# A change to a kernel

A Trainium2 kernel in Tile. Each change is traced through the code before it is run; then its result is given, and at the end why.

## The inputs

From the reference program:

~~~python
kernel_name = 'mk_conv_preact_d4_conv_nchw128_4a3cc7'
~~~

The reference program's inputs, by name, type and shape:

~~~text
x: float32 [8, 128, 64, 64]
L0_conv_conv_w: float32 [64, 64, 3, 3]
L0_conv_conv_b: float32 [64]
L0_conv_expand_w: float32 [64, 128]
L0_conv_concat_w: float32 [128, 64]
L0_conv_concat_b: float32 [64]
L0_conv_ln_g: float32 [64]
L0_conv_ln_b: float32 [64]
L0_conv_in_w: float32 [64, 256]
L0_conv_in_b: float32 [256]
L0_conv_conv1d_w: float32 [3, 128]
L0_conv_conv1d_b: float32 [128]
L0_conv_xproj_w: float32 [128, 36]
L0_conv_dt_w: float32 [4, 128]
L0_conv_dt_b: float32 [128]
L0_conv_A_log: float32 [128, 16]
L0_conv_D_ssm: float32 [128]
L0_conv_out_w: float32 [128, 64]
L0_conv_out_b: float32 [64]
L1_conv_w_down: float32 [128, 128, 9]
L1_conv_w_up: float32 [128, 128, 9]
L1_conv_w_right: float32 [128, 128, 9]
L1_conv_w_left: float32 [128, 128, 9]
L2_conv_w1: float32 [128, 128, 5, 1]
L2_conv_w3: float32 [128, 1, 3, 1]
L2_conv_w4: float32 [128, 3, 1, 8]
L3_conv_offset_w: float32 [27, 128, 3, 3]
L3_conv_offset_b: float32 [27]
L3_conv_dcn_w: float32 [128, 128, 3, 3]
L3_conv_dcn_b: float32 [128]
L3_conv_gamma: float32 [128]
L3_conv_beta: float32 [128]
~~~

## The kernel

This version passes the check below. Parts that the changes do not touch are left out, as marked.

~~~python
from contextlib import ExitStack
import numpy as np
import concourse.bass as bass
import concourse.tile as tile
from concourse import mybir
from concourse._compat import with_exitstack
from concourse.masks import make_identity
F32 = mybir.dt.float32
I32 = mybir.dt.int32
AF = mybir.ActivationFunctionType
ALU = mybir.AluOpType
PSUM = bass.MemoryType.PSUM
DRAM = bass.MemoryType.DRAM
P = 128
B, C, H, W = 8, 128, 64, 64
HW = H * W
NB2 = B // 2
GC, D, DI, N, R, KC = 64, 64, 128, 16, 4, 3
T = 512
TR = T // W
NCH = HW // T
KK = 9
SIDE = H + 3
DEEP = H + 4
NT = HW // P
@with_exitstack
def conv_preact_kernel(ctx: ExitStack, tc: tile.TileContext, a: dict, out: bass.AP):
    nc = tc.nc
    x_in = a["x"].rearrange("b c h w -> b c (h w)")
    y_out = out.rearrange("b c h w -> b c (h w)")
    const = ctx.enter_context(tc.tile_pool(name="const", bufs=1))
    dram = ctx.enter_context(tc.tile_pool(name="dram", bufs=1, space=DRAM))
    ident = const.tile([P, P], F32, name="ident")
    make_identity(nc, ident)
# ... lines 35 to 37 left out
    nc.gpsimd.affine_select(
        out=gview, in_=gview, pattern=[[-4, 32], [0, 4]], compare_op=ALU.is_ge,
        fill=0.0, base=0, channel_multiplier=1,
    )
    nc.gpsimd.affine_select(
        out=gview, in_=gview, pattern=[[4, 32], [0, 4]], compare_op=ALU.is_ge,
        fill=0.0, base=3, channel_multiplier=-1,
# ... lines 45 to 47 left out
    x1d = [dram.tile([C, HW], F32, name=f"x1d{b}") for b in range(B)]
    x2d = [dram.tile([C, HW], F32, name=f"x2d{b}") for b in range(B)]
    od = [dram.tile([C, HW], F32, name=f"od{b}") for b in range(B)]
    x3d = [dram.tile([C, HW], F32, name=f"x3d{b}") for b in range(B)]
    tables = [dram.tile([SIDE * DEEP, 2 * C], F32, name=f"table{b}") for b in range(B)]
    norm1 = const.tile([P, B, 2], F32, name="norm1")
    layer0(tc, a, ident, gmat, x_in, x1d, norm1)
    norm2 = {}
    with tc.tile_pool(name="x", bufs=1) as xp, tc.tile_pool(name="l1", bufs=2) as w2, tc.tile_pool(
        name="l1ps", bufs=4, space=PSUM
    ) as pp, tc.manual_schedule():
        X = [xp.tile([P, HW, NB2], F32, name=f"X{i}") for i in range(2)]
        for i in range(2):
            run(load_x(tc, w2, x1d, norm1, X[i], i))
        run(propagate(tc, a, w2, pp, X))
        for b in range(B):
            st = w2.tile([P, NCH, 6], F32, name="st2")
            run(residual(tc, w2, x1d, x2d, X[b // NB2], b, st))
            norm2[b] = group_norm(tc, w2, pp, gmat, eps, st, "ps_gn")
            keep = const.tile([P, 2], F32, name=f"norm2_{b}")
            for i in range(2):
                nc.vector.tensor_copy(keep[:, i : i + 1], norm2[b][i])
            norm2[b] = keep[:, 0:1], keep[:, 1:2]
    st = const.tile([P, B * NCH, 6], F32, name="bn_st")
    with tc.tile_pool(name="l2w", bufs=1) as wp, tc.tile_pool(name="l2", bufs=2) as w2, tc.tile_pool(
        name="l3", bufs=2) as w3, tc.tile_pool(name="l2ps", bufs=2, space=PSUM) as p2, tc.tile_pool(
        name="l3ps", bufs=3, space=PSUM
    ) as p3, tc.manual_schedule():
        two = Layer2(tc, a, ident, gmat, eps, x2d, x3d, tables, norm2, wp, w2, p2)
        three = Layer3(tc, a, ident, tables, od, st, wp, w3, p3)
        plans = {}
        for b in range(B):
            for when, what in two.plan(b).items():
                plans.setdefault(b * two.TICKS + when, []).extend(what)
        for n in range(min(plans), (B + 1) * two.TICKS):
            b, i = n // two.TICKS - 1, n % two.TICKS
            if b >= 0:
                three.tick(b, i, two.done[b])
            for f in plans.pop(n, ()):
                f()
        while three.late:
            three.tick()
    finish(tc, a, eps, od, x3d, y_out, st, const)
def layer0(tc, a, ident, gmat, x_in, x1d, norm1):
    nc = tc.nc
    CH = 2 * T
    CR = CH // W
    NCK = HW // CH
# ... lines 96 to 105 stand in the diff
                nc.sync.dma_start(t[sl], src)
            return t
        ALL, LO, HI = slice(0, P), slice(0, 64), slice(64, P)
        both = lambda src: ((LO, src), (HI, src))
        expand_t = load("expand_t", [P, D], (ALL, a["expand_t"]))
        concat_w = load("concat_w", [P, D], (ALL, a["concat_w"]))
        in_w = load("in_w", [P, 2 * DI], *both(a["in_w"]))
        xproj_w = load("xproj_w", [DI, R + 2 * N], (ALL, a["xproj_w"]))
        xdt_t = load("xdt_t", [R, DI], (slice(0, R), a["xdt_t"]))
        dt_w = load("dt_w", [R, DI], (slice(0, R), a["dt_w"]))
        concat_b = load("concat_b", [P, 1], *both(a["concat_b"]))
        ln_g = load("ln_g", [P, 1], *both(a["ln_g"]))
        ln_b = load("ln_b", [P, 1], *both(a["ln_b"]))
        in_b = load("in_b", [DI, 2], (ALL, a["in_b"]))
        c1_w = load("c1_w", [DI, KC], (ALL, a["conv1d_w"]))
        c1_rows = load("c1_rows", [P, KC * DI], (ALL, a["conv1d_rows"].to_broadcast([P, KC * DI])))
# ... lines 122 to 132 stand in the diff
            eps = wp.tile([P, 1], F32, name="eps0")
            nc.gpsimd.memset(eps, 1e-5)
            def ps_g(name):
                return pg.tile([P, T], F32, tag="g", name=name)
            avg = wp.tile([P, P], F32, name="avg")
            nc.gpsimd.memset(avg, 0.0)
            nc.gpsimd.memset(avg[LO, 0:D], 1.0 / D)
            nc.gpsimd.memset(avg[HI, D:P], 1.0 / D)
            ps = ps_g("ps_ec")
            nc.tensor.matmul(ps[LO, 0:D], lhsT=expand_t, rhs=concat_w, start=True, stop=True)
            ec = wp.tile([D, D], F32, name="ec")
            nc.vector.tensor_copy(ec, ps[LO, 0:D])
            row = wp.tile([D, 1], F32, name="row")
            nc.vector.reduce_sum(row, ec, axis=mybir.AxisListType.X)
            nc.vector.tensor_scalar_mul(row, row, -1.0 / D)
            ecc = wp.tile([D, D], F32, name="ecc")
            nc.vector.tensor_scalar_add(ecc, ec, row)
            ps = ps_g("ps_cb")
            nc.tensor.matmul(ps[:, 0:1], lhsT=avg, rhs=concat_b, start=True, stop=True)
            cbc = wp.tile([P, 1], F32, name="cbc")
            nc.vector.tensor_sub(cbc, concat_b, ps[:, 0:1])
            ps = ps_g("ps_ib")
            for i in range(2):
                nc.tensor.matmul(
                    ps[:, i : i + 1], lhsT=in_w[LO, i * DI : (i + 1) * DI], rhs=ln_b[LO], start=True, stop=True
                )
            nc.vector.tensor_add(in_b, in_b, ps[:, 0:2])
            nc.vector.tensor_scalar_mul(in_w, in_w, ln_g)
            w_k = wp.tile([P, KC, DI], F32, name="w_k")
            nc.vector.tensor_mul(
                w_k, c1_rows.rearrange("p (k i) -> p k i", i=DI), in_w[:, 0:DI].unsqueeze(1).to_broadcast([P, KC, DI])
            )
            b_xc = wp.tile([DI, KC], F32, name="b_xc")
            nc.vector.tensor_copy(b_xc[:, 0:1], c1_w[:, 2:3])
            for i in (1, 2):
                nc.vector.tensor_add(b_xc[:, i : i + 1], b_xc[:, i - 1 : i], c1_w[:, 2 - i : 3 - i])
            nc.vector.tensor_scalar(b_xc, b_xc, in_b[:, 0:1], c1_b, ALU.mult, ALU.add)
            ps = ps_g("ps_dt")
# ... lines 171 to 204 stand in the diff
                nc.tensor.matmul(ps[:, 0:1], lhsT=gmat, rhs=mv[:, 0:1], start=True, stop=True)
                nc.vector.tensor_copy(gm, ps[:, 0:1])
                dm = w2.tile([P, 3], F32, name=f"{name}_dm")
                nc.vector.tensor_sub(dm[:, 0:1], mv[:, 0:1], gm)
                nc.vector.scalar_tensor_tensor(
                    dm[:, 1:2], dm[:, 0:1], dm[:, 0:1], mv[:, 1:2], ALU.mult, ALU.add
                )
                ps = ps_g("ps_gv")
                nc.tensor.matmul(ps[:, 0:1], lhsT=gmat, rhs=dm[:, 1:2], start=True, stop=True)
                nc.vector.tensor_copy(dm[:, 2:3], ps[:, 0:1])
                return dm[:, 2:3]
            total = B * NCK
            norm0 = {}
            S = {}
            events = {}
            variances = []
            def logs(halves):
                for e, ln in halves:
                    nc.scalar.activation(ln, e, AF.Ln, bias=1.0)
                for v, _ in variances:
                    nc.scalar.activation(v, v, AF.Ln, bias=eps)
                nc.scalar.preload_act_table_set("exp_and_others")
                for v, rs in variances:
                    nc.scalar.activation(rs, v, AF.Exp, scale=-0.5)
                variances.clear()
            def at(when, what):
# ... lines 231 to 236 stand in the diff
                    at_next = lambda: nc.vector.bn_stats(st[:, i, :], xs)
                    return at_next
# ... lines 239 to 253 stand in the diff
                t0 = 16 * c
# ... lines 255 to 281 stand in the diff
                    nc.scalar.copy(s["sq"], ps)
                    variances.append((s["sq"], s["sq"]))
                def t_norm():
                    q = s["q"] = w2.tile([P, KC - 1 + T], F32, name="q")
                    if g == 0:
                        nc.gpsimd.memset(q[LO, 0 : KC - 1], 0.0)
                    nc.gpsimd.tensor_mul(q[:, KC - 1 :], s["tc"], s["sq"])
                def t_edge():
                    q = s["q"]
# ... lines 291 to 320 stand in the diff
                        s["rv"] = w2.tile([DI, 2, T], F32, name="rv", bufs=1)
                    ps = ps_g("ps_v")
                    nc.tensor.matmul(ps, lhsT=w_dt, rhs=s["xc"][:, h], start=True, stop=True)
                    nc.scalar.activation(s["e"][:, h], ps, AF.Abs, bias=dt_b)
                    nc.scalar.activation(s["rv"][:, h], ps, AF.Relu, bias=dt_b)
                def v_exp():
                    nc.scalar.activation(s["e"], s["e"], AF.Exp, scale=-1.0)
                def v_log():
                    s["ln"] = w2.tile([DI, 2, T], F32, name="ln", bufs=1)
# ... lines 330 to 359 stand in the diff
                        s["ps_c"] = ps_g("ps_c")
                        s["res"] = w2.tile([P, 2, T], F32, name="res")
                    for k in ks:
                        dy, dx = k // 3 - 1, k % 3 - 1
                        for h, sl in enumerate((HI, LO)):
                            q0 = r0 + 8 * h
                            o0, o1 = max(0, -(q0 + dy)), min(TR, H - q0 - dy)
                            c0, c1 = max(0, -dx), min(W, W - dx)
                            nc.tensor.matmul(
                                s["ps_c"].rearrange("p (r w) -> p r w", w=W)[sl, o0:o1, c0:c1],
                                lhsT=conv[HI, k, :],
                                rhs=s["xn"][HI, 1 + 8 * h + o0 + dy : 1 + 8 * h + o1 + dy, c0 + dx : c1 + dx],
                                start=(k == 4), stop=(k == taps[-1]),
                            )
                    if taps[-1] in ks:
                        for h, sl in enumerate((HI, LO)):
                            nc.scalar.activation(
# ... lines 377 to 389 stand in the diff
                    res = res.rearrange("p h t -> p (h t)")
                    nc.gpsimd.tensor_add(res, res, xr)
                    nc.sync.dma_start(x1d[b][:, g * CH : (g + 1) * CH], res)
                def out_stats():
                    if g == 0:
                        s["st"] = w2.tile([P, 8, 6], F32, name="st1")
                    else:
                        s["st"] = S[c - 1]["st"]
                    for h in range(2):
                        nc.vector.bn_stats(s["st"][:, 2 * g + h, :], s["res"][:, h])
                def out_norm():
                    mv = w2.tile([P, 2], F32, name="mv1")
                    nc.vector.bn_aggr(mv, s["st"].rearrange("p a s -> p (a s)"))
# ... lines 403 to 506 stand in the diff
                    step_decay(i + 2)
                if 0 <= i < n_steps:
                    step_scan(i)
                if 0 <= i - 1 < n_steps:
# ... lines 511 to 518 stand in the diff
        pass
def load_x(tc, pool, x1d, norm1, X, group):
    nc = tc.nc
    E = 2 * T
    for i in range(NB2):
        b = group * NB2 + i
        gm, rs = norm1[:, b, 0:1], norm1[:, b, 1:2]
        shift = pool.tile([P, 1], F32, name="shift")
        nc.vector.scalar_tensor_tensor(shift, gm, -1.0, rs, ALU.mult, ALU.mult)
        for s in range(0, HW, E):
            x = pool.tile([P, E], F32, name="x1_in", bufs=4)
            nc.sync.dma_start(x, x1d[b][:, s : s + E])
            nc.scalar.activation(X[:, s : s + E, i], x, AF.Identity, bias=shift, scale=rs)
        yield
def propagate(tc, a, wp, psum, X):
    nc = tc.nc
    K, PAD = 9, 4
    for name in ("w_down", "w_up", "w_right", "w_left"):
        w = wp.tile([P, K, P], F32, tag="w_dir", name=name, bufs=2)
        nc.sync.dma_start(w, a[name])
        if name in ("w_down", "w_up"):
            views = [v.rearrange("p (h w) b -> p h w b", w=W) for v in X]
        else:
            views = [v.rearrange("p (h w) b -> p w h b", w=W) for v in X]
        reverse = name in ("w_up", "w_left")
        for s in range(1, H):
            cur = H - 1 - s if reverse else s
            prev = cur + 1 if reverse else cur - 1
            for v in views:
                ps = psum.tile([P, W, NB2], F32, name="ps_l1")
                for k in [PAD] + [k for k in range(K) if k != PAD]:
                    c0, c1 = max(0, PAD - k), min(W, W + PAD - k)
                    nc.tensor.matmul(
                        ps[:, c0:c1, :],
                        lhsT=w[:, k, :],
                        rhs=v[:, prev, c0 + k - PAD : c1 + k - PAD, :],
                        start=(k == PAD),
                        stop=(k == K - 1),
                    )
                nc.vector.scalar_tensor_tensor(v[:, cur], ps, 0.0, v[:, cur], ALU.max, ALU.add)
                yield
def group_norm(tc, pool, psum, gmat, eps, st, tag):
    nc = tc.nc
    mv = pool.tile([P, 2], F32, name="gn_mv")
    nc.vector.bn_aggr(mv, st.rearrange("p a s -> p (a s)"))
    ps = psum.tile([P, T], F32, tag=tag, name="gn_ps")
    nc.tensor.matmul(ps[:, 0:1], lhsT=gmat, rhs=mv[:, 0:1], start=True, stop=True)
    n = pool.tile([P, 4], F32, name="gn", bufs=4)
    gm, rs, shift, dm = (n[:, i : i + 1] for i in range(4))
    nc.vector.tensor_copy(gm, ps[:, 0:1])
    nc.vector.tensor_sub(dm, mv[:, 0:1], gm)
    nc.vector.scalar_tensor_tensor(rs, dm, dm, mv[:, 1:2], ALU.mult, ALU.add)
    nc.tensor.matmul(ps[:, 1:2], lhsT=gmat, rhs=rs, start=True, stop=True)
    nc.scalar.activation(rs, ps[:, 1:2], AF.Sqrt, bias=eps)
    nc.vector.reciprocal(rs, rs)
    nc.vector.scalar_tensor_tensor(shift, gm, -1.0, rs, ALU.mult, ALU.mult)
    return rs, shift
def residual(tc, pool, x1d, x2d, X, b, st):
    nc = tc.nc
    for g in range(NCH):
        s = slice(g * T, (g + 1) * T)
# ... lines 580 to 584 left out
        nc.vector.bn_stats(st[:, g, :], x2)
        yield
class Layer2:
    TICKS = 96
    def __init__(self, tc, a, ident, gmat, eps, x2d, x3d, tables, norm2, wp, w2, pp):
        self.tc, self.ident, self.gmat, self.eps = tc, ident, gmat, eps
        self.x2d, self.x3d, self.tables, self.norm2 = x2d, x3d, tables, norm2
        self.w2, self.pp = w2, pp
# ... lines 593 to 600 left out
        for k in range(3):
            nc.vector.tensor_copy(
                self.w4[:, k, :].rearrange("p (i g) -> p i g", g=8),
                w4s[:, k, :].unsqueeze(1).to_broadcast([P, 16, 8]),
# ... lines 605 to 613 left out
        for half in range(2):
            sl = slice(half * 64, half * 64 + 64)
            nc.gpsimd.iota(
                base_i[sl, :, :, :, 0], pattern=[[2, NT], [1, 3], [0, 3]],
                base=half - 1, channel_multiplier=0,
            )
            nc.gpsimd.iota(
                base_i[sl, :, :, :, 1], pattern=[[0, NT], [0, 3], [1, 3]],
                base=-1, channel_multiplier=1,
            )
        self.base = wp.tile([P, NT, 2 * KK], F32, name="base")
        nc.vector.tensor_copy(self.base, base_i.rearrange("p t i j c -> p t (i j c)"))
        zero = wp.tile([DEEP, 4, C], F32, name="zero")
        nc.vector.memset(zero, 0.0)
        for b in range(B):
            tab = tables[b].rearrange("(x y) (s c) -> x y s c", y=DEEP, c=C)
# ... lines 630 to 633 left out
        self.x3h = wp.tile([P, H // 2 + 2, W], F32, name="x3h")
        nc.vector.memset(self.x3h, 0.0)
        edge = wp.tile([P, 1], F32, name="edge")
        nc.vector.tensor_add(edge, ident[:, W - 1 : W], ident[:, P - 1 : P])
        self.inside = wp.tile([P, 1], F32, name="inside")
        nc.vector.tensor_scalar(self.inside, edge, -1.0, 1.0, ALU.mult, ALU.add)
        self.done = {}
    def plan(self, b):
        nc, w2, pp = self.nc, self.w2, self.pp
        events = {}
        def at(when, f, *args):
            events.setdefault(when, []).append(lambda: f(*args))
        rows = lambda ap: ap.rearrange("p (r w) -> p r w", w=W)
        x2_rows, x3_rows = rows(self.x2d[b]), rows(self.x3d[b])
        S = {}
        def x2_load(g):
            lo, hi = max(0, g * TR - 1), min(H, g * TR + TR + 3)
            S["x2", g] = w2.tile([P, TR + 4, W], F32, name="x2", bufs=3)
            at_ = lo - (g * TR - 1)
            nc.sync.dma_start(S["x2", g][:, at_ : at_ + hi - lo, :], x2_rows[:, lo:hi, :])
            S["in", g] = lo, hi, at_
        def x2_norm(g):
            rs, shift = self.norm2[b]
            lo, hi, at_ = S["in", g]
            S["xn", g] = w2.tile([P, TR + 4, W], F32, name="xn2")
            sl = slice(at_, at_ + hi - lo)
            nc.scalar.activation(S["xn", g][:, sl, :], S["x2", g][:, sl, :], AF.Identity, bias=shift, scale=rs)
        def t1_product(g):
            r0 = g * TR
            first, last = (r0 + 1 if g else 0), min(H, r0 + TR + 1)
            t1 = S["t1", g] = w2.tile([P, TR + 2, W], F32, name="t1")
            if g == 0:
                nc.vector.memset(t1[:, 0, :], 0.0)
            else:
                nc.scalar.copy(t1[:, 0:2, :], S["t1", g - 1][:, TR : TR + 2, :])
            if last < r0 + TR + 1:
                nc.vector.memset(t1[:, TR + 1, :], 0.0)
            for a0, a1 in ([(0, 1)] if g == 0 else []) + [(r0 + 1, last)]:
                ps = pp.tile([P, TR, W], F32, tag="l2a", name="ps_t1")
                for k in (2, 0, 1, 3, 4):
# ... lines 674 to 676 left out
                    i0 = k - 2 - (r0 - 1)
                    nc.tensor.matmul(
                        ps[:, o0 - a0 : o1 - a0, :],
                        lhsT=self.w1[:, k, :],
                        rhs=S["xn", g][:, i0 + o0 : i0 + o1, :],
# ... lines 682 to 684 left out
                nc.scalar.copy(t1[:, a0 - r0 + 1 : a1 - r0 + 1, :], ps[:, 0 : a1 - a0, :])
        def t4_product(g):
            ps = S["t4", g] = pp.tile([P, TR, W], F32, tag="l2b", name="ps_t4", bufs=1)
            for k in (1, 0, 2):
                dx = 2 * (k - 1)
                c0, c1 = max(0, -dx), min(W, W - dx)
                nc.tensor.matmul(
                    ps[:, :, c0:c1],
                    lhsT=self.w4[:, k, :],
                    rhs=S["xn", g][:, 1 : 1 + TR, c0 + dx : c1 + dx],
# ... lines 695 to 697 left out
        def t3_start(g):
            acc = S["acc", g] = pp.tile([P, TR, W], F32, tag="l2a", name="ps_t3")
            nc.scalar.activation(acc, S["t1", g][:, 0:TR, :], AF.Identity, scale=self.w3[:, 0:1])
        def t3_gate(g):
            acc, t1, t4 = S["acc", g], S["t1", g], S["t4", g]
            nc.vector.scalar_tensor_tensor(acc, t1[:, 1 : 1 + TR, :], self.w3[:, 1:2], acc, ALU.mult, ALU.add)
            t3 = w2.tile([P, TR, W], F32, name="t3")
            nc.vector.scalar_tensor_tensor(t3, t1[:, 2 : 2 + TR, :], self.w3[:, 2:3], acc, ALU.mult, ALU.add)
# ... lines 706 to 709 left out
        def x3_stats(g):
            if g == 0:
                S["st"] = w2.tile([P, NCH, 6], F32, name="st3")
            nc.vector.bn_stats(S["st"][:, g, :], S["x3", g])
        def x3_norm_stats():
            S["n3"] = group_norm(self.tc, w2, pp, self.gmat, self.eps, S["st"], "l2a")
        HR = H // 2
        def x3_load(u):
            r0 = u * HR
            lo, hi = max(0, r0 - 1), min(H, r0 + HR + 1)
            S["x3h"] = self.x3h
            S["at"] = slice(lo - (r0 - 1), hi - (r0 - 1))
            nc.sync.dma_start(S["x3h"][:, S["at"], :], x3_rows[:, lo:hi, :])
        def x3_norm():
            rs, shift = S["n3"]
            v = S["x3h"][:, S["at"], :]
            nc.scalar.activation(v, v, AF.Identity, bias=shift, scale=rs)
        def tokens(u, g, slot):
            tab = self.tables[b].rearrange("(x y) (s c) -> x y s c", y=DEEP, c=C)
            x3 = S["x3h"].rearrange("p r w -> p (r w)")
            ps = pp.tile([P, 4, P], F32, tag="l2a", name="ps_tok")
            for j in range(4):
                at_ = (1 + 2 * (4 * g + j)) * W + slot
                nc.tensor.transpose(ps[:, j, :], x3[:, at_ : at_ + P], self.ident)
            if slot == 0:
                S["tok"] = w2.tile([P, 4, 2, C], F32, name="tok")
                nc.scalar.copy(S["tok"][:, :, 0, :], ps)
                return
            tok = S["tok"]
            nc.scalar.activation(tok[:, :, 1, :], ps, AF.Identity, scale=self.inside)
            for r in range(2):
                y0 = 2 + u * HR + 8 * g + r
                lo = r * W
                nc.sync.dma_start(
                    tab[2 : 2 + W, y0 : y0 + 7 : 2, :, :].rearrange("x y s c -> x y (s c)"),
                    tok[lo : lo + W].rearrange("p y s c -> p y (s c)"),
                )
                nc.sync.dma_start(tab[1:2, y0 : y0 + 7 : 2, 1, :], tok[lo : lo + 1, :, 0, :])
        def offsets(ks, u):
            if 4 in ks:
                S["off"] = pp.tile([P, TR, W], F32, tag="l2b", name="ps_off", bufs=1)
            for k in ks:
                dy, dx = k // 3 - 1, k % 3 - 1
                c0, c1 = max(0, -dx), min(W, W - dx)
                for j in range(4):
                    r0 = u * HR + j * TR
# ... lines 756 to 782 left out
        def positions():
# ... lines 784 to 786 left out
            S["mask"] = w2.tile([P, NT, KK], F32, name="mask", bufs=1)
# ... lines 788 to 805 left out
        def weights(dy):
            lo, hi = S["up"], S["pos"]
# ... lines 808 to 840 left out
class Layer3:
# ... lines 842 to 844 left out
        self.ident, self.tables, self.od, self.st = ident, tables, od, st
        self.w2, self.pp = w2, pp
# ... lines 847 to 882 left out
        ps = self.pp.tile([P, self.G3, P], F32, name="ps_s")
# ... lines 884 to 894 left out
        ps = self.pp.tile([P, N2], F32, name="ps_o", bufs=1)
# ... lines 896 to 900 left out
    def bias(self, b, t0, ps):
# ... lines 902 to 905 left out
        self.nc.scalar.activation(o, ps, AF.Identity, bias=self.dcn_b)
# ... lines 907 to 917 left out
def finish(tc, a, eps, od, x3d, y_out, st, wp):
# ... lines 919 to 924 left out
    mv = wp.tile([P, 2], F32, name="bn_mv")
# ... lines 926 to 930 left out
    with tc.tile_pool(name="l3e", bufs=4) as ep:
# ... lines 932 to 994 left out
~~~

## The check

Each version is built for the chip and then run in the instruction-level simulator with its race detector on. The run must end, and the outputs must be finite and agree with the reference within bounds. A version can fail by a data race, a semaphore race, a deadlock, NaN or inf, wrong values, a read of memory that it has not written, or a refusal by the build. The simulator fills memory that was never written with NaN and refuses most reads of bytes that still belong to an earlier tile. Tile gives a tile its slot at its first write; tiles of one tag take their slots in the order in which the code first writes them, while other ready work may be reordered; a deadlock over slots is found when the kernel is built. The race detector takes semaphore waits and drains, with what follows from them, as order. Queue order serves between TensorE's matmuls and transposes, except in the row-tile case below; on another engine it does not order a compute instruction's write after an earlier compute instruction's read, whatever the distance. It also counts as data races, when nothing orders them, two engines on one PSUM bank and 32-partition quadrant, reads included; two matmuls from different row tiles of one tiling mode into one bank and quadrant; and two Pool instructions in which different Q7 cores both read or both write the same 16 partitions, the cores being counted from each operand's start partition. A wait on an engine's compute instruction covers its earlier compute instructions. Most reads of SBUF or PSUM bytes last written under another tensor's name are refused, padding included.

## Change 1, to the kernel above

~~~diff
--- before.py
+++ after.py
@@ -96,10 +96,9 @@
     with ExitStack() as ctx:
         wp = ctx.enter_context(tc.tile_pool(name="l0w", bufs=1))
         w2 = ctx.enter_context(tc.tile_pool(name="l0", bufs=2))
-        pu = ctx.enter_context(tc.tile_pool(name="l0u", bufs=2, space=PSUM))
-        pdt = ctx.enter_context(tc.tile_pool(name="l0dt", bufs=1, space=PSUM))
+        pu = ctx.enter_context(tc.tile_pool(name="l0u", bufs=1, space=PSUM))
         py = ctx.enter_context(tc.tile_pool(name="l0y", bufs=1, space=PSUM))
-        pg = ctx.enter_context(tc.tile_pool(name="l0g", bufs=1, space=PSUM))
+        pg = ctx.enter_context(tc.tile_pool(name="l0g", bufs=2, space=PSUM))
         def load(name, shape, *parts):
             t = wp.tile(shape, F32, name=name)
             for sl, src in parts:
@@ -122,11 +121,16 @@
         c1_b = load("c1_b", [DI, 1], (ALL, a["conv1d_b"]))
         dt_b = load("dt_b", [DI, 1], (ALL, a["dt_b"]))
         d_ssm = load("d_ssm", [DI, 1], (ALL, a["D_ssm"]))
-        a_neg = load("a_neg", [DI, N], (ALL, a["A_log"]))
         conv = load("conv", [P, 9, GC], (HI, a["conv_w"]))
         out_w = load("out_w", [DI, D], (ALL, a["out_w"]))
         out_b = load("out_b", [P, 1], *both(a["out_b"]))
         conv_b = load("conv_b", [P, 1], *both(a["conv_b"]))
+        where_d = lambda q: 32 * (q % 4) + 16 * (q // 4)
+        a_neg = wp.tile([P, 8, 2], F32, name="a_neg")
+        for q in range(8):
+            d0 = where_d(q)
+            for k in range(2):
+                nc.sync.dma_start(a_neg[:, q, k : k + 1], a["A_log"][d0 : d0 + 16, 8 * k : 8 * k + 8].unsqueeze(2))
         with tc.manual_schedule():
             nc.scalar.preload_act_table_set("exp_and_others")
             nc.vector.tensor_add(out_b, out_b, concat_b)
@@ -171,34 +175,24 @@
             nc.tensor.matmul(ps[:, 0:DI], lhsT=xdt_t, rhs=dt_w, start=True, stop=True)
             w_dt = wp.tile([DI, DI], F32, name="w_dt")
             nc.vector.tensor_copy(w_dt, ps[:, 0:DI])
-            w_bc = wp.tile([DI, 2, 8, N], F32, name="w_bc")
+            w_bc = wp.tile([DI, 2, 2, 16, 8], F32, name="w_bc")
             for i in range(2):
-                nc.vector.tensor_copy(
-                    w_bc[:, i], xproj_w[:, R + i * N : R + (i + 1) * N].unsqueeze(1).to_broadcast([DI, 8, N])
-                )
+                for k in range(2):
+                    r0 = R + i * N + 8 * k
+                    nc.vector.tensor_copy(
+                        w_bc[:, i, k], xproj_w[:, r0 : r0 + 8].unsqueeze(1).to_broadcast([DI, 16, 8])
+                    )
             nc.scalar.activation(a_neg, a_neg, AF.Exp)
             nc.vector.tensor_scalar_mul(a_neg, a_neg, -1.0)
-            quad = wp.tile([P, 32], F32, name="quad")
-            nc.vector.tensor_copy(quad, ident[:, 0:32])
-            for j in range(1, 4):
-                nc.vector.tensor_add(quad, quad, ident[:, 32 * j : 32 * j + 32])
-            m_u = wp.tile([P, 4, 8, N], F32, name="m_u")
-            nc.vector.tensor_copy(
-                m_u, quad.rearrange("p (r d) -> p r d", d=8).unsqueeze(3).to_broadcast([P, 4, 8, N])
-            )
-            m_dt = wp.tile([P, 4, 8, N], F32, name="m_dt")
-            nc.vector.tensor_mul(
-                m_dt, m_u, a_neg.unsqueeze(1).unsqueeze(1).to_broadcast([P, 4, 8, N])
-            )
-            m_y = wp.tile([P, 4, 32], F32, name="m_y")
+            m_y = wp.tile([P, 2, 32], F32, name="m_y")
             nc.gpsimd.memset(m_y, 1.0)
             nc.gpsimd.affine_select(
-                out=m_y, in_=m_y, pattern=[[128, 4], [-16, 32]], compare_op=ALU.is_ge,
+                out=m_y, in_=m_y, pattern=[[128, 2], [-8, 32]], compare_op=ALU.is_ge,
                 fill=0.0, base=0, channel_multiplier=1,
             )
             nc.gpsimd.affine_select(
-                out=m_y, in_=m_y, pattern=[[-128, 4], [16, 32]], compare_op=ALU.is_ge,
-                fill=0.0, base=15, channel_multiplier=-1,
+                out=m_y, in_=m_y, pattern=[[-128, 2], [8, 32]], compare_op=ALU.is_ge,
+                fill=0.0, base=7, channel_multiplier=-1,
             )
             def norm_product(mv, gm, name):
                 ps = ps_g("ps_gn")
@@ -231,6 +225,7 @@
                 events.setdefault(when, []).append(what)
             def plan_stats(b, t0):
                 st = w2.tile([P, 8, 6], F32, name="st0")
+                n0 = norm0[b] = {}
                 def part(i):
                     xs = w2.tile([P, T], F32, name="x_st")
                     nc.sync.dma_start(xs, x_in[b][:, i * T : (i + 1) * T])
@@ -239,15 +234,28 @@
                 def done():
                     mv = w2.tile([P, 2], F32, name="mv0")
                     nc.vector.bn_aggr(mv, st.rearrange("p a s -> p (a s)"))
-                    gm = w2.tile([P, 1], F32, name="gm0")
-                    rs = w2.tile([P, 1], F32, name="rs0")
-                    variances.append((norm_product(mv, gm, "n0"), rs))
-                    norm0[b] = gm, rs
+                    n0["gm"] = w2.tile([P, 1], F32, name="gm0")
+                    n0["rs"] = w2.tile([P, 1], F32, name="rs0")
+                    variances.append((norm_product(mv, n0["gm"], "n0"), n0["rs"]))
+                def fold():
+                    gm, rs = n0["gm"], n0["rs"]
+                    n0["shift"] = w2.tile([P, 1], F32, name="shift0")
+                    nc.vector.scalar_tensor_tensor(n0["shift"], gm, -1.0, rs, ALU.mult, ALU.mult)
+                    for name, w, bias in (("ecc", ecc, cbc), ("ec", ec, out_b)):
+                        own = n0[name] = w2.tile([D, 2, D], F32, name=f"{name}_b")
+                        nc.vector.tensor_scalar_mul(own, w.unsqueeze(1).to_broadcast([D, 2, D]), rs[LO])
+                        ps = ps_g("ps_fold")
+                        nc.tensor.matmul(
+                            ps[:, 0:1], lhsT=own.rearrange("p i d -> p (i d)"), rhs=gm[LO], start=True, stop=True
+                        )
+                        n0[name, "b"] = w2.tile([P, 1], F32, name=f"{name}_bias")
+                        nc.vector.tensor_sub(n0[name, "b"], bias, ps[:, 0:1])
                 for i in range(8):
                     box = {}
                     at(t0 + 2 * i, lambda i=i, box=box: box.update(f=part(i)))
                     at(t0 + 2 * i + 3, lambda box=box: box["f"]())
                 at(t0 + 20, done)
+                at(t0 + 37, fold)
             def plan_chunk(c):
                 b, g = c // NCK, c % NCK
                 r0 = g * CR
@@ -255,27 +263,19 @@
                 s = S[c] = {}
                 lo, hi = max(0, r0 - 1), min(H, r0 + CR + 1)
                 first = lo - (r0 - 1)
-                n_rows = hi - lo
+                rows = slice(first, first + hi - lo)
                 def load_x():
-                    s["xr"] = w2.tile([P, CR + 2, W], F32, name="xr", bufs=4)
-                    nc.sync.dma_start(
-                        s["xr"][:, first : first + n_rows, :], x_in[b].rearrange("p (r w) -> p r w", w=W)[:, lo:hi, :]
-                    )
-                def normalize():
-                    gm, rs = norm0[b]
-                    s["xn"] = w2.tile([P, CR + 2, W], F32, name="xn", bufs=4)
-                    sl = slice(first, first + n_rows)
-                    nc.vector.tensor_scalar(s["xn"][:, sl, :], s["xr"][:, sl, :], gm, rs, ALU.subtract, ALU.mult)
-                def half_x(h, rows=LO):
-                    return s["xn"][rows, 1 + 8 * h : 9 + 8 * h, :].rearrange("p r w -> p (r w)")
+                    s["xf"] = w2.tile([D, 2, T], F32, name="xf")
+                    nc.sync.dma_start(s["xf"], x_in[b][LO, g * CH : (g + 1) * CH].rearrange("p (h t) -> p h t", h=2))
                 def t_product():
+                    n0 = norm0[b]
                     ps = ps_g("ps_t")
                     for h, sl in enumerate((LO, HI)):
-                        nc.tensor.matmul(ps[sl, :], lhsT=ecc, rhs=half_x(h), start=True, stop=True)
-                    s["tc"] = w2.tile([P, T], F32, name="tcen")
-                    s["sq"] = w2.tile([P, T], F32, name="sq")
-                    nc.scalar.activation(s["sq"], ps, AF.Square, bias=cbc)
-                    nc.scalar.activation(s["tc"], ps, AF.Identity, bias=cbc)
+                        nc.tensor.matmul(ps[sl, :], lhsT=n0["ecc"][:, 0, :], rhs=s["xf"][:, h], start=True, stop=True)
+                    s["tc"] = w2.tile([P, T], F32, name="tcen", bufs=1)
+                    s["sq"] = w2.tile([P, T], F32, name="sq", bufs=1)
+                    nc.scalar.activation(s["sq"], ps, AF.Square, bias=n0["ecc", "b"])
+                    nc.scalar.activation(s["tc"], ps, AF.Identity, bias=n0["ecc", "b"])
                 def t_var():
                     ps = ps_g("ps_var")
                     nc.tensor.matmul(ps, lhsT=avg, rhs=s["sq"], start=True, stop=True)
@@ -291,30 +291,31 @@
                     if g:
                         nc.scalar.copy(q[LO, 0 : KC - 1], S[c - 1]["q"][HI, T:])
                     nc.scalar.copy(q[HI, 0 : KC - 1], q[LO, T:])
-                def xs_product(h):
-                    q, sl = s["q"], (LO, HI)[h]
-                    if h == 0:
-                        s["xz"] = w2.tile([DI, 4, T], F32, name="xz", bufs=1)
-                    ps = ps_g("ps_x")
+                def xs_product():
+                    q = s["q"]
+                    s["act"] = w2.tile([DI, 4, T], F32, name="act", bufs=3)
+                    s["xc"], s["zs"] = s["act"][:, 0:2], s["act"][:, 2:4]
+                    ps = [ps_g("ps_x") for _ in range(2)]
                     for k in range(KC):
-                        nc.tensor.matmul(
-                            ps, lhsT=w_k[sl, k, :], rhs=q[sl, k : k + T], start=(k == 0), stop=(k == KC - 1)
-                        )
-                    edge = KC - 1 if g == 0 and h == 0 else 0
-                    x = s["xz"][:, h]
-                    nc.scalar.activation(x[:, edge:], ps[:, edge:], AF.Identity, bias=b_xc[:, 2:3])
-                    for i in range(edge):
-                        nc.scalar.activation(x[:, i : i + 1], ps[:, i : i + 1], AF.Identity, bias=b_xc[:, i : i + 1])
-                def z_product(h):
-                    q, sl = s["q"], (LO, HI)[h]
-                    ps = ps_g("ps_z")
-                    nc.tensor.matmul(ps, lhsT=in_w[sl, DI:], rhs=q[sl, KC - 1 :], start=True, stop=True)
-                    nc.scalar.activation(s["xz"][:, 2 + h], ps, AF.Identity, bias=in_b[:, 1:2])
-                def silu():
-                    act = w2.tile([DI, 4, T], F32, name="act", bufs=3)
-                    nc.scalar.activation(act, s["xz"], AF.Silu)
+                        for h, sl in enumerate((LO, HI)):
+                            nc.tensor.matmul(
+                                ps[h], lhsT=w_k[sl, k, :], rhs=q[sl, k : k + T], start=(k == 0), stop=(k == KC - 1)
+                            )
+                    for h in range(2):
+                        edge = KC - 1 if g == 0 and h == 0 else 0
+                        x = s["xc"][:, h]
+                        nc.scalar.activation(x[:, edge:], ps[h][:, edge:], AF.Silu, bias=b_xc[:, 2:3])
+                        for i in range(edge):
+                            nc.scalar.activation(x[:, i : i + 1], ps[h][:, i : i + 1], AF.Silu, bias=b_xc[:, i : i + 1])
                     nc.scalar.preload_act_table_set("exp_and_others")
-                    s["xc"], s["zs"] = act[:, 0:2], act[:, 2:4]
+                def z_product():
+                    q = s["q"]
+                    ps = [ps_g("ps_z") for _ in range(2)]
+                    for h, sl in enumerate((LO, HI)):
+                        nc.tensor.matmul(ps[h], lhsT=in_w[sl, DI:], rhs=q[sl, KC - 1 :], start=True, stop=True)
+                    for h in range(2):
+                        nc.scalar.activation(s["zs"][:, h], ps[h], AF.Silu, bias=in_b[:, 1:2])
+                    nc.scalar.preload_act_table_set("exp_and_others")
                 def v_product(h):
                     if h == 0:
                         s["e"] = w2.tile([DI, 2, T], F32, name="e", bufs=1)
@@ -330,30 +331,46 @@
                     logs([(s["e"], s["ln"])])
                 def v_round():
                     s["w"] = w2.tile([DI, 2, T], F32, name="w", bufs=1)
-                    nc.vector.tensor_scalar(s["w"], s["e"], 1.0, 1.0, ALU.add, ALU.subtract)
+                    nc.gpsimd.tensor_scalar(s["w"], s["e"], 1.0, 1.0, ALU.add, ALU.subtract)
+                    nc.gpsimd.tensor_sub(s["w"], s["e"], s["w"])
                 def v_sum(h):
                     if h == 0:
                         s["dt"] = w2.tile([DI, 2, T], F32, name="dt")
                         s["u"] = w2.tile([DI, 2, T], F32, name="u")
                     w, dt = s["w"][:, h], s["dt"][:, h]
-                    nc.gpsimd.tensor_sub(w, s["e"][:, h], w)
                     nc.gpsimd.tensor_add(w, w, s["ln"][:, h])
                     nc.gpsimd.tensor_add(dt, w, s["rv"][:, h])
                     nc.gpsimd.tensor_mul(s["u"][:, h], dt, s["xc"][:, h])
-                def bc_product(i, h):
-                    if i == 0:
-                        s["bc", h] = w2.tile([P, 2, T], F32, name="bc", bufs=3)
-                    ps = ps_g("ps_bc")
+                def b_product(h):
+                    s["B", h] = pu.tile([P, 2, T], F32, name="B_ps")
+                    for k in range(2):
+                        nc.tensor.matmul(
+                            s["B", h][:, k], lhsT=w_bc[:, 0, k].rearrange("p d n -> p (d n)"), rhs=s["xc"][:, h],
+                            start=True, stop=True,
+                        )
+                def c_product(h, k):
+                    if k == 0:
+                        s["C", h] = w2.tile([P, 2, T], F32, name="C", bufs=3)
+                    ps = ps_g("ps_C")
                     nc.tensor.matmul(
-                        ps, lhsT=w_bc[:, i].rearrange("p d n -> p (d n)"), rhs=s["xc"][:, h], start=True, stop=True
+                        ps, lhsT=w_bc[:, 1, k].rearrange("p d n -> p (d n)"), rhs=s["xc"][:, h], start=True, stop=True
                     )
-                    nc.scalar.copy(s["bc", h][:, i], ps)
+                    nc.scalar.copy(s["C", h][:, k], ps)
                 def y_gate(h):
                     y = s["y", h] = w2.tile([DI, T], F32, name="y", bufs=3)
                     nc.vector.scalar_tensor_tensor(y, s["xc"][:, h], d_ssm, s["ps_y", h], ALU.mult, ALU.add)
                 def y_mul(h):
                     y = s["y", h]
                     nc.gpsimd.tensor_mul(y, y, s["zs"][:, h])
+                def load_again():
+                    s["xr"] = w2.tile([P, CR + 2, W], F32, name="xr")
+                    nc.sync.dma_start(s["xr"][:, rows, :], x_in[b].rearrange("p (r w) -> p r w", w=W)[:, lo:hi, :])
+                def normalize():
+                    n0 = norm0[b]
+                    s["xn"] = w2.tile([P, CR + 2, W], F32, name="xn", bufs=1)
+                    nc.scalar.activation(
+                        s["xn"][HI, rows, :], s["xr"][HI, rows, :], AF.Identity, bias=n0["shift"][HI], scale=n0["rs"][HI]
+                    )
                 taps = [4] + [k for k in range(9) if k != 4]
                 def conv_taps(ks):
                     if 4 in ks:
@@ -377,13 +394,15 @@
                                 s["res"][HI, h], s["ps_c"][sl], AF.Relu, bias=conv_b[sl]
                             )
                 def y_product():
+                    n0 = norm0[b]
                     ps = ps_g("ps_o")
+                    x = s["xr"][LO, 1 : 1 + CR, :].rearrange("p (h r) w -> p h (r w)", h=2)
                     for h, sl in enumerate((LO, HI)):
-                        nc.tensor.matmul(ps[sl], lhsT=ec, rhs=half_x(h), start=True, stop=False)
+                        nc.tensor.matmul(ps[sl], lhsT=n0["ec"][:, 0, :], rhs=x[:, h], start=True, stop=False)
                     for h, sl in enumerate((LO, HI)):
                         nc.tensor.matmul(ps[sl], lhsT=out_w, rhs=s["y", h], start=False, stop=True)
                     for h, sl in enumerate((LO, HI)):
-                        nc.scalar.activation(s["res"][LO, h], ps[sl], AF.Relu, bias=out_b[sl])
+                        nc.scalar.activation(s["res"][LO, h], ps[sl], AF.Relu, bias=n0["ec", "b"][sl])
                 def out_add():
                     res = s["res"]
                     xr = s["xr"][:, 1 : 1 + CR, :].rearrange("p r w -> p (r w)")
@@ -403,104 +422,96 @@
                     variances.append((norm_product(mv, norm1[:, b, 0:1], "n1"), norm1[:, b, 1:2]))
                 def also(f, *args):
                     return lambda: f(*args)
-                at(t0 - 33, load_x)
-                at(t0 - 27, normalize)
-                at(t0 - 25, t_product)
-                at(t0 - 24, t_var)
+                at(t0 - 40, load_x)
+                at(t0 - 31, t_product)
+                at(t0 - 30, t_var)
                 if c == 0:
-                    at(t0 - 39, also(logs, []))
-                    at(t0 - 23, also(logs, []))
-                at(t0 - 21, t_norm)
-                at(t0 - 19, t_edge)
+                    at(t0 - 45, also(logs, []))
+                    at(t0 - 29, also(logs, []))
+                at(t0 - 27, t_norm)
+                at(t0 - 25, t_edge)
+                at(t0 - 22, xs_product)
+                at(t0 - 20, z_product)
                 for h in range(2):
-                    at(t0 - 16 + h, also(xs_product, h))
-                    at(t0 - 14 + h, also(z_product, h))
-                    at(t0 - 11 + h, also(v_product, h))
-                    at(t0 - 6 + 2 * h, also(v_sum, h))
-                    for i in range(2):
-                        at(t0 - 6 + 2 * h + i, also(bc_product, i, h))
-                    at(t0 + 10 + 8 * h, also(y_gate, h))
-                    at(t0 + 11 + 8 * h, also(y_mul, h))
-                at(t0 - 13, silu)
-                at(t0 - 10, v_exp)
-                at(t0 - 9, v_round)
-                at(t0 - 7, v_log)
-                at(t0 + 14, also(conv_taps, taps[0:5]))
-                at(t0 + 15, also(conv_taps, taps[5:9]))
-                at(t0 + 25, y_product)
-                at(t0 + 26, out_add)
-                at(t0 + 30, out_stats)
+                    at(t0 - 18 + h, also(v_product, h))
+                    at(t0 - 12 + 2 * h, also(v_sum, h))
+                    for k in range(2):
+                        at(t0 - 4 + 8 * h + k, also(c_product, h, k))
+                    at(t0 - 1 + 8 * h, also(b_product, h))
+                    at(t0 + 11 + 8 * h, also(y_gate, h))
+                    at(t0 + 12 + 8 * h, also(y_mul, h))
+                at(t0 - 16, v_exp)
+                at(t0 - 15, v_round)
+                at(t0 - 13, v_log)
+                at(t0 - 1, load_again)
+                at(t0 + 4, normalize)
+                for j in range(3):
+                    at(t0 + 7 + j, also(conv_taps, taps[3 * j : 3 * j + 3]))
+                at(t0 + 22, y_product)
+                at(t0 + 23, out_add)
+                at(t0 + 26, out_stats)
                 if g == NCK - 1:
-                    at(t0 + 36, out_norm)
+                    at(t0 + 32, out_norm)
             def where(i):
-                return i // 16, i // 8 % 2, i // 2 % 4, 2 * (i % 2)
+                return i // 16, i // 8 % 2, i % 8
             steps = {}
-            def spread(i, ps, mask, src):
-                c, h, r, j0 = where(i)
-                for j in (0, 1):
-                    q = slice(32 * (j0 + j), 32 * (j0 + j) + 32)
-                    nc.tensor.matmul(
-                        ps[:, j, :],
-                        lhsT=mask[q, r].rearrange("p d n -> p (d n)"),
-                        rhs=S[c][src][q, h, :],
-                        start=True, stop=True,
-                    )
-            def step_u(i):
-                steps[i]["bc"] = pu.tile([P, 2, T], F32, name="u_ps")
-                spread(i, steps[i]["bc"], m_u, "u")
-            def step_dt(i):
-                steps[i] = {"dt": pdt.tile([P, 2, T], F32, name="dt_ps")}
-                spread(i, steps[i]["dt"], m_dt, "dt")
+            def step_spread(i, name):
+                c, h, q = where(i)
+                d0 = where_d(q)
+                to = w2.tile([P, T], F32, name=f"{name}_s", bufs=4)
+                steps.setdefault(i, {})[name] = to
+                nc.sync.dma_start(to, S[c][name][d0 : d0 + 16, h].unsqueeze(1).to_broadcast([16, 8, T]))
             def step_decay(i):
+                c, h, q = where(i)
                 da = steps[i]["da"] = w2.tile([P, 2, T], F32, name="da", bufs=3)
-                nc.scalar.activation(da, steps[i]["dt"], AF.Exp)
+                for k in range(2):
+                    nc.scalar.activation(da[:, k], steps[i]["dt"], AF.Exp, scale=a_neg[:, q, k : k + 1])
             def step_scan(i):
-                c, h, r, j0 = where(i)
+                c, h, q = where(i)
                 s, st = S[c], steps[i]
-                if r == 0 and j0 == 0:
-                    s["carry", h] = w2.tile([P, 4, 4], F32, name="carry")
-                nc.vector.tensor_mul(
-                    st["bc"], st["bc"], s["bc", h][:, 0].unsqueeze(1).to_broadcast([P, 2, T])
-                )
-                hb = st["hb"] = w2.tile([P, 2, T], F32, name="hb", bufs=5)
-                for j in (0, 1):
+                if q == 0:
+                    s["carry", h] = w2.tile([P, 8, 2], F32, name="carry")
+                ub = pu.tile([P, 2, T], F32, name="ub_ps")
+                nc.vector.tensor_mul(ub, st["u"].unsqueeze(1).to_broadcast([P, 2, T]), s["B", h])
+                hb = st["hb"] = w2.tile([P, 2, T], F32, name="hb", bufs=2)
+                for k in (0, 1):
                     if h:
-                        start = s["carry", 0][:, r, j0 + j : j0 + j + 1]
+                        start = s["carry", 0][:, q, k : k + 1]
                     elif c % NCK:
-                        start = S[c - 1]["carry", 1][:, r, j0 + j : j0 + j + 1]
+                        start = S[c - 1]["carry", 1][:, q, k : k + 1]
                     else:
                         start = 0.0
-                    nc.vector.tensor_tensor_scan(
-                        hb[:, j, :], st["da"][:, j, :], st["bc"][:, j, :], start, ALU.mult, ALU.add
-                    )
+                    nc.vector.tensor_tensor_scan(hb[:, k, :], st["da"][:, k, :], ub[:, k, :], start, ALU.mult, ALU.add)
             def step_carry(i):
-                c, h, r, j0 = where(i)
-                nc.scalar.copy(S[c]["carry", h][:, r, j0 : j0 + 2], steps[i]["hb"][:, :, T - 1])
+                c, h, q = where(i)
+                nc.scalar.copy(S[c]["carry", h][:, q, :], steps[i]["hb"][:, :, T - 1])
             def step_weigh(i):
-                c, h, r, j0 = where(i)
-                hb = steps[i]["hb"]
-                nc.gpsimd.tensor_mul(hb, hb, S[c]["bc", h][:, 1].unsqueeze(1).to_broadcast([P, 2, T]))
+                c, h, q = where(i)
+                hc = steps[i]["hc"] = w2.tile([P, 2, T], F32, name="hc", bufs=4)
+                nc.gpsimd.tensor_mul(hc, steps[i]["hb"], S[c]["C", h])
             def round_sum(i):
-                c, h, r, _ = where(i)
-                if r == 0:
+                c, h, q = where(i)
+                if q == 0:
                     S[c]["ps_y", h] = py.tile([DI, T], F32, name="ps_y")
-                for j in range(4):
-                    nc.tensor.matmul(
-                        S[c]["ps_y", h][32 * j : 32 * j + 32, :],
-                        lhsT=m_y[:, r, :],
-                        rhs=steps[i + j // 2]["hb"][:, j % 2, :],
-                        start=(r == 0), stop=(r == 3),
-                    )
+                for k in range(2):
+                    for j in range(2):
+                        jj = (q + j) % 4
+                        nc.tensor.matmul(
+                            S[c]["ps_y", h][32 * jj : 32 * jj + 32, :],
+                            lhsT=m_y[:, q // 4, :],
+                            rhs=steps[i + j]["hc"][:, k, :],
+                            start=(q < 4 and k == 0), stop=(q >= 4 and k == 1),
+                        )
             n_steps = 16 * total
             for c in range(total):
                 plan_chunk(c)
                 if c % NCK == 0:
-                    plan_stats(c // NCK, 16 * c - 64)
+                    plan_stats(c // NCK, 16 * c - 80)
             for i in range(min(events), n_steps + 60):
-                if 0 <= i + 1 < n_steps:
-                    step_u(i + 1)
-                if 0 <= i + 2 < n_steps:
-                    step_dt(i + 2)
+                if 0 <= i + 5 < n_steps:
+                    step_spread(i + 5, "dt")
+                if 0 <= i + 3 < n_steps:
+                    step_spread(i + 3, "u")
                 if 0 <= i - 1 < n_steps:
                     step_carry(i - 1)
                 if 0 <= i + 2 < n_steps:
@@ -511,8 +522,8 @@
                     step_weigh(i - 1)
                 for what in events.pop(i, ()):
                     what()
-                if i % 2 and 0 <= i - 3 < n_steps:
-                    round_sum(i - 3)
+                if i % 2 == 0 and 0 <= i - 4 < n_steps:
+                    round_sum(i - 4)
             logs([])
 def run(thread):
     for _ in thread:
~~~

### Trace

1. Hunks in order.
   - PSUM pools: `pu` bufs 2→1, `pdt` gone, `pg` 1→2.
   - `a_neg` becomes `[P, 8, 2]`, filled by 16 DMAs through `where_d`.
   - `w_bc` becomes `[DI,2,2,16,8]`; `quad`, `m_u`, `m_dt` go; `m_y` becomes `[P,2,32]`.
   - `plan_stats` gains `n0` and `fold` at +37 (tags `shift0`, `ecc_b`, `ec_b`, two biases), and starts at 16c-80.
   - `plan_chunk`: `xf` replaces the early `xr`/`xn`; `tcen`, `sq` have bufs 1; Silu is read straight from PSUM; `xz` goes; `B_ps` is in PSUM, `C` in SBUF; `xr` is reloaded and `xn` is HI only.
   - `y_product` uses the folded weights; all event ticks move.
   - Steps: DMA spreads `dt_s`, `u_s` (bufs 4), `da` 3, `hb` 2, `hc` 4, `ub_ps`; `round_sum` is rewritten.

2. PSUM space. `B_ps` and `ub_ps` are each `[P,2,T]`, 4096 bytes, two banks; with bufs=1 that is 4. `ps_y` takes 1 and tag `g` takes 2. The total is 7 of 8 banks. SBUF: removed are two `xr` (9.2 KB), three `xn` (13.8), `xz` (8), three `hb` (12), `tcen`/`sq` (4), `m_u`/`m_dt` (4); added are `hc` (16), `dt_s`/`u_s` (16), `xf` (8), folded weights (2). It shrinks.

3. Does the partition layout agree? The spread source is `[d0 : d0 + 16, h].unsqueeze(1).to_broadcast([16, 8, T])`, so partition p holds d0 + p//8. The step-0 dim stays in its partition, and a repeating source is allowed by the Trainium skill's DMA page. The destination is `[128, 512]`, with equal element count and order; no printed line tells whether differing ranks are refused. `w_bc[:, i, k]` broadcasts 8 columns to `[16,8]`, so column p is n = 8k + p%8. `a_neg[:, q, k]` takes rows d0.., columns 8k.., flattened the same way. All three agree.

4. Does `m_y` select the right rows? Both selects give p + 128v in [8col, 8col+7], so col = p//8 + 16v. `round_sum` runs at even ticks, so q is 0, 2, 4, 6 and (q+j)//4 = q//4. Row 32*jj + col equals 32(q%4) + 16(q//4) + p//8, which is `where_d(q)` + p//8. For jj=0: q=0,k=0 starts; q=0,k=1 adds; q=4,k=0 adds; q=4,k=1 stops. The start bit clears only its own quadrant. Correct, and every quadrant gets one start.

5. Ring `dt_s`, 4 slots. Tick i writes i+5 before `step_decay(i + 2)`, so i+2..i+5 are live: four. The slot of i+1 was last read at tick i-1. `u_s`: i+3 written, scan i still to come: four. `da`: i, i+1, i+2, three slots. `hb`: `step_carry(i-1)` precedes `step_scan(i)`, and weigh(i-1) follows; live are i-1 and i, and i-2 ended at tick i-1. `hc`: at even i, weigh(i-1) makes i-4..i-1 live, four, then `round_sum(i-4)` frees two. Each fits exactly.

6. Are spread sources ready? Step 0's dt spread runs at tick -5 and u at -3; `v_sum` runs at -12 and -10. `dt` c is last read at tick 16c+10; the third `dt` tile is written at 16c+20. Fine.

7. `B_ps` with one slot. h=0 is made by the event at t0-1, after scan(t0-1), the last reader of the previous half. h=1 comes at t0+7, after scan(t0+7). First read at t0+8. `ub_ps` is written and read within one step. The `tensor_mul` takes `u_s` from SBUF and `B` from PSUM, one PSUM tensor input, as the PSUM page requires. The scan's second tensor is `ub`, its other `da` in SBUF. Closed.

8. `C`, 3 bufs: made at t0-4 and t0+4, read until ticks t0+8 and t0+16; the next is t0+12. Three at most. `hb` and `C` are SBUF, so `nc.gpsimd.tensor_mul` touches no PSUM, and all operands start at partition 0.

9. Could tag `g` with two slots deadlock? `xs_product` first writes both tiles and evacuates both before the next allocation. `ps_c` spans t0+7..t0+9. Modulo 16 the other users fall at 0, 1, 2, 4, 5, 6, 10, 12, 13, 14, 15; none at 8 or 9. At 10 `ps_c` has been read by Relu at 9. At 12 an earlier chunk's `c_product` is planned before the later chunk's `z_product`, and each release precedes the next need. No cycle. LO and HI row tiles in `xs_product` go to distinct banks; reuse waits for ScalarE's read.

10. `fold` inputs. For batch b, c=4b: `done` at 16c-60 appends to `variances`; the v_log of chunk c-2 falls at 16c-45, and for c=0 `at(t0 - 45, also(logs, []))`. `fold` at -43 finds `rs` written. `t_product` at -31 finds `n0["ecc"]`. The algebra: own = w·rs row by row, bias − ownᵀgm, equal to wᵀ((x−gm)rs)+bias. For `t_var` at -30, logs at -29 come from chunk c-1's v_log (16c-16-13), explicit for c=0; `t_norm` at -27.
    Lifetimes: `ec_b` last read at 64b+70, the batch after next folds at 64b+85. `rs` is read until 64b+52, its slot rewritten at 64b+83.

11. `sq`, `tcen` with bufs=1: -31 to -27, next at -15. `act` with 3: first at t0-22, last `y_mul` at t0+20; the fourth tile is at t0+26. `e`, `rv`, `w`, `ln`: -18 to -10, next at -2. `q`: two slots, `t_edge` reads the previous chunk's at -25, and the third tile is written at -11. `carry`: first write at tick base+1, last read by scan base+15, slot rewritten at base+17.

12. Unwritten reads? `xn` is written in `[HI, rows]` only; conv reads `s["xn"][HI, ...]`, and at g=0, dy=-1, h=0, o0=1 gives row 1, written. `y_product` and `out_add` read `xr` rows 1..16, loaded by `load_again` at t0-1. `xr` with 2 lives to t0+23, its slot reloads at t0+31. `xn` with 1: t0+4..9, next t0+20. `res` starts at +7, stored at +23, and `out_stats` is at +26; slot reuse is at +41.

13. `ps_y` with one slot: rounds at base+4, 6, 8, 10; `y_gate` at base+11; the next start at base+12. `y_product` at t0+22 has both `y` halves, gated at +12 and +20. The last tick: c=31, t0=496, `out_norm` at 528 < 572, closed by `logs([])`.

14. New operands: `tensor_scalar` on GpSimd reads `e` in SBUF with immediates; ScalarE takes `[P,1]` scale pointers; normalize has input, scale and bias all at partition 64. In `fold`, `w` and `rs[LO]` both start at 0, so no cross-quadrant VectorE pair arises.

15. No fault was met. The riskiest access is the spread DMA with its reshaped `[16,8,T]` source into a four-slot ring. Its slots close by the order of `step_spread(i + 5, "dt")` and `step_decay(i + 2)`, and its indexing closes by `where_d` against `m_y`. The remaining doubt is a builder refusal of differing DMA ranks. A pass is expected.

Verdict before the run: it passes the check (chance of passing: 83 in 100).

### Result

The version passed the check. It also gave the right result on a Trainium2 chip.

## Why change 1 passed

A near version deadlocked:

~~~text
DeadlockException: Deadlock detected!
Tile ps_C_757 (needed by I-758, InstMatmult from kernel.py::355) is waiting for a slot of tag 'g' of pool 'l0g' (bufs=2); all of that tag's slots are held by ps_x_706, ps_x_707.
Tile act_705 (needed by I-714, InstActivation from kernel.py::307) is waiting for a slot of tag 'act' (without tag= or offset=, a tile's tag is its name) of pool 'l0' (bufs=2); all of that tag's slots are held by act_321, act_399.
Tile dt_s_740 (needed by I-741, InstDMACopy from kernel.py::463) is waiting for a slot of tag 'dt_s' (without tag= or offset=, a tile's tag is its name) of pool 'l0' (bufs=4); all of that tag's slots are held by dt_s_653, dt_s_675, dt_s_690, dt_s_721.
[cut]
~~~

From that version to this one:

~~~diff
--- before.py
+++ after.py
@@ -294,5 +294,5 @@
                 def xs_product():
                     q = s["q"]
-                    s["act"] = w2.tile([DI, 4, T], F32, name="act")
+                    s["act"] = w2.tile([DI, 4, T], F32, name="act", bufs=3)
                     s["xc"], s["zs"] = s["act"][:, 0:2], s["act"][:, 2:4]
                     ps = [ps_g("ps_x") for _ in range(2)]
@@ -444,8 +444,8 @@
                 at(t0 - 15, v_round)
                 at(t0 - 13, v_log)
-                at(t0 + 6, load_again)
-                at(t0 + 11, normalize)
+                at(t0 - 1, load_again)
+                at(t0 + 4, normalize)
                 for j in range(3):
-                    at(t0 + 13 + j, also(conv_taps, taps[3 * j : 3 * j + 3]))
+                    at(t0 + 7 + j, also(conv_taps, taps[3 * j : 3 * j + 3]))
                 at(t0 + 22, y_product)
                 at(t0 + 23, out_add)
~~~

The easiest place to break is the lifetime of `act`. `xs_product` at t0 - 22 first writes it, and its last reader is the second `y_mul`, at t0 + 20. Chunks are 16 ticks apart, so with two slots chunk c would need at t0 - 22 the slot that chunk c - 2 keeps until t0 - 12, and the writes come earlier in the code than that last read. `name="act", bufs=3` makes it chunk c - 3's slot, last read at t0 - 28. That closes it.

The near version had `name="act"` in a pool of two. Its message says so: act_705 waits on act_321 and act_399. The `ps_x` tiles can be freed only by the Silu that writes `act`, so ps_x_706 and ps_x_707 keep both slots of tag `g` and ps_C_757 waits. The older chunks' remaining steps, which would free their `act` tiles, likely wait in turn behind that Silu and that `C` product in the order of the code. The `dt_s` wait is likely a consequence as well.

The other hunk moves `load_again` and `normalize` earlier, and `conv_taps` to t0 + 7 to t0 + 9, ticks that no other user of `g` takes modulo 16. The printed part of the message names no `ps_c`, and the third slot without that move is not run. The slot rule is Tile's; the lifetimes come from the code.

The trace in hindsight. Step 11 decided it: first write t0 - 22, last `y_mul` t0 + 20, fourth tile t0 + 26, which recounts exactly. Step 9's answer about tag `g` depends on it, because `xs_product` empties its two tiles only once `act` has a slot; step 9 does not make that link.

Step 12 is false in "`res` starts at +7": that is the `tile()` call, and the first write is the Relu at t0 + 9, which is what gives its own reuse at +41. Step 8's "Three at most" is two live `C` tiles by its own ticks. Neither alters the outcome.

The doubt in steps 3 and 15, a refusal of the `[16, 8, T]` source against a `[128, T]` destination, was a guess about the builder; the pass settles it.

To carry over. When a software-pipelined Tile kernel lets an activation write a long-lived tile straight from PSUM, count that tile's ticks from first write to last read against its bufs, because a missing slot also holds the PSUM tiles that feed it.
